# A change to a kernel

A Trainium2 kernel in raw Bass. Each change is traced through the code before it is run; then its result is given, and at the end why.

## The inputs

From the reference program:

~~~python
kernel_name = 'mk_xattn_seq_d4_seqx_r4_3f62eb'
~~~

The reference program's inputs, by name, type and shape:

~~~text
x: float32 [8, 512, 256]
ctx_768: float32 [8, 64, 192]
L0_xattn_Wq1: float32 [256, 1024]
L0_xattn_Wk1: float32 [256, 1024]
L0_xattn_Wv1: float32 [256, 1024]
L0_xattn_Wo1: float32 [1024, 256]
L0_xattn_bo1: float32 [256]
L0_xattn_Wq2: float32 [256, 1024]
L0_xattn_Wk2: float32 [192, 1024]
L0_xattn_Wv2: float32 [192, 1024]
L0_xattn_Wo2: float32 [1024, 256]
L0_xattn_bo2: float32 [256]
L0_xattn_Wp: float32 [256, 2048]
L0_xattn_bp: float32 [2048]
L0_xattn_W2: float32 [1024, 256]
L0_xattn_b2: float32 [256]
L0_xattn_g1: float32 [256]
L0_xattn_be1: float32 [256]
L0_xattn_g2: float32 [256]
L0_xattn_be2: float32 [256]
L0_xattn_g3: float32 [256]
L0_xattn_be3: float32 [256]
L1_xattn_pre_w1: float32 [192, 256]
L1_xattn_pre_w2: float32 [256, 256]
L1_xattn_norm_w: float32 [4, 256]
L1_xattn_in_proj_w: float32 [4, 1024, 256]
L1_xattn_conv_w: float32 [4, 512, 4]
L1_xattn_conv_b: float32 [4, 512]
L1_xattn_x_proj_w: float32 [4, 48, 512]
L1_xattn_dt_proj_w: float32 [4, 512, 16]
L1_xattn_dt_proj_b: float32 [4, 512]
L1_xattn_A_log: float32 [4, 512, 16]
L1_xattn_D_param: float32 [4, 512]
L1_xattn_out_proj_w: float32 [4, 256, 512]
L1_xattn_final_norm_w: float32 [256]
L2_xattn_ln1_w: float32 [256]
L2_xattn_ln1_b: float32 [256]
L2_xattn_ln2_w: float32 [192]
L2_xattn_ln2_b: float32 [192]
L2_xattn_ln3_w: float32 [256]
L2_xattn_ln3_b: float32 [256]
L2_xattn_Wq: float32 [256, 256]
L2_xattn_Wkv: float32 [192, 512]
L2_xattn_Wproj: float32 [256, 256]
L2_xattn_bproj: float32 [256]
L2_xattn_W1: float32 [256, 1024]
L2_xattn_b1: float32 [1024]
L2_xattn_W2: float32 [1024, 256]
L2_xattn_b2: float32 [256]
L3_xattn_Wq: float32 [256, 256]
L3_xattn_bq: float32 [256]
L3_xattn_Wk: float32 [256, 192]
L3_xattn_bk: float32 [256]
L3_xattn_Wv: float32 [256, 192]
L3_xattn_bv: float32 [256]
L3_xattn_Wd: float32 [256, 256]
L3_xattn_bd: float32 [256]
L3_xattn_g_q: float32 [256]
L3_xattn_be_q: float32 [256]
L3_xattn_g_kv: float32 [192]
L3_xattn_be_kv: float32 [192]
~~~

## The kernel

This version passes the check below. Parts that the changes do not touch are left out, as marked.

~~~python
from contextlib import ExitStack
import concourse.bass as bass
from concourse import mybir
F32 = mybir.dt.float32
ALU = mybir.AluOpType
ACT = mybir.ActivationFunctionType
AX = mybir.AxisListType
P = 128
B, T, D, DC = 8, 512, 256, 192
PRE, S1 = 64, 576
KD = D // P
M = 64
# ... lines 13 to 34 left out
        self.before, self.n = 0, n
# ... lines 36 to 40 left out
        self.before, self.n = i * share + start, 0
class Core:
    def __init__(self, nc, ctx, dram):
# ... lines 44 to 56 left out
        self.one = sb("one", [P, KI])
# ... lines 58 to 71 left out
        at = VEC[name][0] + j
# ... lines 73 to 86 left out
        self.v_full, self.v_free = core.sem(f"{stage}_v_full"), core.sem(f"{stage}_v_free")
# ... lines 88 to 95 left out
    for at, src in parts:
# ... lines 97 to 126 left out
def norm_scale_dve(e, core, nm, ln, s_done, rows, centred, std, out, g):
    e.wait_ge(ln.s_free, s_done)
    for k, r in enumerate(rows):
        last = e.scalar_tensor_tensor(out=out[0:r, k, :], in0=centred[0:r, k, :], scalar=core.v(g, k)[0:r, :],
                                      in1=std[0:r, :], op0=ALU.mult, op1=ALU.mult)
# ... lines 132 to 155 left out
    norm_scale_dve(e, core, nm, ln, S(), [r for r, _ in x], centred, std, out, g)
# ... lines 157 to 167 left out
def self_attention(core):
    at = 0
    normed, at = core.area(at, KD, T)
    centred, at = core.area(at, KD, T)
    squared, at = core.area(at, KD, T)
    std, at = core.area(at, T)
    q, at = core.area(at, 8, T)
    k_, at = core.area(at, 8, T)
    v_, at = core.area(at, 4, INNER)
    probs, at = core.area(at, 4, 2, T)
    probsT, at = core.area(at, 2, 4, T)
    nmax, at = core.area(at, 4, 2)
    sums, at = core.area(at, 4, 2)
    rsum, at = core.area(at, 4, 2)
    wq, wk, wv, wo = (wview(core, 0, 2048 * j, 2 if j < 3 else 8, INNER if j < 3 else D) for j in range(4))
    ln, nm = Lanes(core, "self"), Norm(core, "self")
# ... lines 184 to 200 left out
    with core.nc.Block() as block:
# ... lines 202 to 328 left out
        def _(e):
# ... lines 330 to 338 left out
            def body(b, more):
                V.round(b, V_SHARE, V_BEGIN)
                for m in range(0, 8, 2):
                    e.wait_ge(ln.v_full, V(1))
                    e.tensor_scalar(q[:, m, :], core.lane_v, DH0 ** -0.5, None, ALU.mult).then_inc(ln.v_free, 1)
# ... lines 344 to 363 left out
                for h in range(H0 + LAG):
# ... lines 365 to 391 left out
                    if more and g == VARIANCE_HEAD + 1:
                        e.wait_ge(nm.rstd, 2 * b + 3)
                        for k in range(KD):
                            last = e.scalar_tensor_tensor(out=normed[:, k, :], in0=centred[:, k, :], scalar=core.v("g1", k),
                                                          in1=core.lane_s, op0=ALU.mult, op1=ALU.mult)
# ... lines 397 to 479 left out
        def _(e):
            for b in range(B):
                for n in range(H0 * UNITS):
                    slot = n % (2 * UNITS)
                    e.wait_ge(rsum_ready, b * (H0 * UNITS) + (n + 1))
                    e.tensor_tensor(probs[:, slot], probs[:, slot], rsum[:, slot, :].unsqueeze(2).to_broadcast([P, 2, T]), ALU.mult) \
# ... lines 486 to 488 left out
def cross_attention_0(core):
    heads, width, side = H0, DH0, 1
    tiles, chunks = INNER // P, INNER // P
    at = 0
    normed, at = core.area(at, 2, KD, T)
    squared, at = core.area(at, KD, T)
    std, at = core.area(at, T)
    probs, at = core.area(at, QT, heads * M)
    probsT, at = core.area(at, chunks, T)
    rowmax, at = core.area(at, QT, heads)
    rowsum, at = core.area(at, QT, heads)
    folded, at = core.area(at, 3, 8, B * M)
# ... lines 501 to 512 left out
    ln, nm = Lanes(core, name), Norm(core, name)
# ... lines 514 to 534 left out
    S = in_turn([("var", 0)] + [(what, b + d) for b in range(B + 1) for what, d in (("var", 1), ("out1", -1)) if 0 <= b + d < B])
# ... lines 536 to 566 left out
    with core.nc.Block() as block:
# ... lines 568 to 596 left out
        def _(e):
            def scale(b):
                s_lane_read(e, ("var", b))
                own = normed[:, b % 2]
                e.tensor_tensor(own, own, std.unsqueeze(1).to_broadcast([P, KD, T]), ALU.mult).then_inc(nm.scaled, 1)
            scale(0)
            for n in range(TILES):
# ... lines 604 to 606 left out
                e.tensor_tensor(view, view, rowsum[:, t, :].unsqueeze(2).to_broadcast([P, heads, M]), ALU.mult).then_inc(p_ready, 1)
# ... lines 608 to 711 left out
        def _(e):
# ... lines 713 to 728 left out
            for i in range(FOLDED_K, MADE, 2):
                room(e, i)
                e.tensor_scalar(destination(i), source(i), width ** -0.5, None, ALU.mult).then_inc(copied[0], 1)
# ... lines 732 to 804 left out
def feed_forward(core, name, side, w1, w2, norm, b1, b2, gated, prefetch, beside=None, opening=None):
    at = 0
    normed, at = core.area(at, KD, T)
    centred, at = core.area(at, KD, T)
    squared, at = core.area(at, KD, T)
    std, at = core.area(at, T)
    hidden, at = core.area(at, 8, T)
    gate, at = core.area(at, 2, T)
    ln, nm = Lanes(core, name), Norm(core, name)
# ... lines 814 to 823 left out
    before = lambda lane, i: sum(which == lane for which, _ in groups[:i])
# ... lines 825 to 828 left out
    with core.nc.Block() as block:
# ... lines 830 to 887 left out
        def _(e):
# ... lines 889 to 894 left out
            def body(b, more):
                V.round(b, V_SHARE, 1)
                S.round(b, S_SHARE, 1)
                for i, (which, m) in enumerate(groups):
# ... lines 899 to 906 left out
                    if gated:
                        e.wait_ge(ln.s_free, S())
                        e.scalar_tensor_tensor(out=hidden[:, m, :], in0=bank(i), scalar=core.v(b1, m), in1=gate[:, m % 2, :],
                                               op0=ALU.add, op1=ALU.mult).then_inc(ln.v_free, 1)
# ... lines 911 to 961 left out
        self.core, self.hidden = core, hidden
# ... lines 963 to 966 left out
        core = self.core
# ... lines 968 to 992 left out
        _, at = core.area(0, 4 * KD * T)
        self.context, at = core.area(at, 2, B * M)
        self.ctx_squared, at = core.area(at, 2, B * M)
        self.ctx_std, at = core.area(at, B * M)
        self.k_all, at = core.area(at, KD, B * M)
        self.v_all, at = core.area(at, B // 2, D)
        self.kblk, at = core.area(at, 2, KD, 8 * M)
# ... lines 1000 to 1033 left out
def cross_attention_2(core):
# ... lines 1035 to 1037 left out
    at = 0
    normed, at = core.area(at, KD, T)
    centred, at = core.area(at, 2, KD, T)
    squared, at = core.area(at, KD, T)
    at = two.end
    std, at = core.area(at, T)
    q, at = core.area(at, tiles, T)
    mixed, at = core.area(at, tiles, T)
    probs, at = core.area(at, QT, heads * M)
    probsT, at = core.area(at, chunks, T)
    rowmax, at = core.area(at, QT, heads)
    rowsum, at = core.area(at, QT, heads)
    kblk, vblk, wq, wo = two.kblk, two.vblk, two.wq, two.wo
    name = "cross2"
    ln, nm = Lanes(core, name), Norm(core, name)
# ... lines 1053 to 1069 left out
    S = in_turn([("var", 0), ("query", 0)] + [
        (what, b + d) for b in range(B + 1) for what, d in (("var", 1), ("mix", -1), ("query", 1)) if 0 <= b + d < B and (what, b + d) != ("var", 0)] + [("out1", B - 1)])
# ... lines 1072 to 1083 left out
    with core.nc.Block() as block:
# ... lines 1085 to 1100 left out
        def _(e):
            def scale(b):
                s_lane_read(e, ("var", b))
                e.tensor_tensor(normed, centred[:, b % 2], std.unsqueeze(1).to_broadcast([P, KD, T]), ALU.mult).then_inc(nm.scaled, 1)
            scale(0)
            for n in range(TILES):
# ... lines 1107 to 1111 left out
                e.tensor_tensor(view, view, rowsum[:, t, :].unsqueeze(2).to_broadcast([P, heads, M]), ALU.mult).then_inc(p_ready, 1)
# ... lines 1113 to 1301 left out
    core.second.w_count = core.w_count[0]
# ... lines 1303 to 1305 left out
def last_attention(core):
    at = 0
    centred, at = core.area(at, 4, KD, T)
    squared, at = core.area(at, 4, KD, T)
    square_sum, at = core.area(at, 4, T)
    kqg, vo, offset, bias = (core.third.kqg, core.third.vo, core.third.offset, core.third.bias)
    rstd, at = core.area(at, 2, 8)
    probs, at = core.area(at, 2, QT, 2 * M)
    probsT, at = core.area(at, T)
    rowmax, at = core.area(at, 8)
    rowsum, at = core.area(at, 8)
# ... lines 1317 to 1326 left out
    with core.nc.Block() as block:
# ... lines 1328 to 1391 left out
        def _(e):
# ... lines 1393 to 1398 left out
            def shift(p):
# ... lines 1400 to 1406 left out
                e.tensor_tensor(groups(own), groups(banks[:, p % 2, :]), spread(rstd[:, p % 2, :]), ALU.mult).then_inc(soft, 1)
# ... lines 1408 to 1414 left out
            def normalise(p):
# ... lines 1416 to 1421 left out
                e.tensor_tensor(own, own, rowsum.unsqueeze(2).to_broadcast([P, 8, M]), ALU.mult).then_inc(soft, 1)
# ... lines 1423 to 1496 left out
    at = FOLD_AT + layer % 2 * (TAPS * KD * DI + DI) + j * KD * DI
    return core.work[:, at:at + KD * DI].rearrange("p (k n) -> p k n", k=KD)
def fold_row(core, layer):
    at = FOLD_AT + layer % 2 * (TAPS * KD * DI + DI) + TAPS * KD * DI
# ... lines 1501 to 1508 left out
def fold_taps(e, core):
    for layer in range(LAYERS):
        raw, taps = fold_part(core, layer, TAPS - 1), [fold_part(core, layer, j) for j in range(TAPS - 1)]
        e.wait_ge(core.taps_raw[layer % 2], RAW_LOAD * (layer // 2 + 1))
        for tap in taps:
            e.tensor_tensor(tap[:, 1, :], raw[:, 1, :], tap[:, 0, :], ALU.mult).then_inc(core.taps_folded, 1)
        e.wait_ge(core.taps_folded, layer * 7 + 3)
        for tap in taps:
            e.tensor_tensor(tap[:, 0, :], raw[:, 0, :], tap[:, 0, :], ALU.mult).then_inc(core.taps_folded, 1)
        e.wait_ge(core.taps_folded, layer * 7 + 6)
        e.tensor_tensor(raw, raw, fold_row(core, layer).unsqueeze(1).to_broadcast([P, KD, DI]), ALU.mult).then_inc(core.taps_folded, 1)
def store_taps(e, core, layer):
    at = FOLD_AT + layer % 2 * (TAPS * KD * DI + DI)
# ... lines 1522 to 1537 left out
    core.first_loaded, core.middle_loaded = core.sem("first_loaded"), core.sem("middle_loaded")
    core.out_loaded, core.z_loaded = core.sem("out_loaded"), core.sem("z_loaded")
    core.taps_raw = [core.sem("taps_raw0"), core.sem("taps_raw1")]
    core.taps_folded, core.taps_stored = core.sem("taps_folded"), core.sem("taps_stored")
    core.taps = core.nc.dram_tensor("mamba_taps", (LAYERS, P, TAPS * KD * DI), F32, kind="Internal").ap()
# ... lines 1543 to 1559 left out
LANE_V = table("E3", "C", "H1", "H2", "F0", "E1")
# ... lines 1561 to 1564 left out
def v_at(N, name):
    return BEFORE_V[name] + 1 if N[1] == -2 else val(N, len(LANE_V), V_BASE + LANE_V[name] + 1)
# ... lines 1567 to 1572 left out
def mamba(core):
    at = 0
    ring, at = core.area(at, RING, 2, TC)
    dt_rep, at = core.area(at, 2, 2, TC)
    u_rep, at = core.area(at, 2, 2, TC)
    x, at = core.area(at, 2, KI, TC)
    z, at = core.area(at, 2, KI, TC)
    dt, at = core.area(at, KI, TC)
    u, at = core.area(at, KI, TC)
    normed, at = core.area(at, 2, KD, TC + TAPS - 1)
    xdbl, at = core.area(at, TC)
    state, at = core.area(at, UN)
    decay, at = core.area(at, UN)
    decay_next, at = core.area(at, UN)
    fold, at = core.area(at, 64)
    far, at = core.area(at, 2)
    tiny, at = core.area(at, 1)
    scrap, at = core.area(at, 24)
# ... lines 1591 to 1604 left out
    ln = Lanes(core, "mamba")
    S = lambda name: core.sem(f"mamba_{name}")
# ... lines 1607 to 1612 left out
    u_done, kept, saved = S("u_done"), S("kept"), S("saved")
# ... lines 1614 to 1637 left out
    def reset_of(c):
        return 64 * (c % CHUNKS) if c % CHUNKS < B else None
    E_AT = ((23, 25), (27, 28), (30, 31), (2, 3))
    G_AT, PE_B, PE_C, PE_H, PE_F = (10, 11), (6, 5), 7, (15, 19), (24, 21, 13, 29)
    def project_x(e, m, half, c, lane, nb, full):
        p = reset_of(c)
        for j in ((3, 2), (1, 0))[half]:
            d = TAPS - 1 - j
            for a, b in ([(0, TC)] if p is None or d == 0 else [(0, p), (p + d, TC)] if p else [(d, TC)]):
# ... lines 1647 to 1668 left out
        mm.then_inc(ln.v_full, 1)
    def late_pe(e, N, j, c, xi, nb, gone):
        if j == E_AT[3][0]:
            e.wait_ge(ln.v_free, v_before(N, "E3"))
        for half in range(2):
            if j == E_AT[3][half]:
                project_x(e, 3, half, c + 1, lane_v, nb, ln.v_full)
        if j == PE_B[1]:
            if N[1] >= 0:
                e.wait_ge(gated, gated_at(previous(N), KI - 1))
            if N[1] >= 0:
                e.matmul(ybank[1], core.ident[:], chunk(c + CHUNKS - 1)[:, 1, :], start=True, stop=False)
                for k in range(KI):
                    mm = e.matmul(ybank[1], out_w[:, k, P:D], gone[:, k, :], start=False, stop=(k == KI - 1))
            else:
                mm = e.matmul(ybank[1][:, 0:2], core.ident[:], core.ident[:, 0:2], start=True, stop=True)
            mm.then_inc(y_full, 1)
        if j == PE_B[0]:
            e.wait_ge(ln.s_free, s_before(N, "B0"))
            if N[1] >= 0:
                e.matmul(lane_s, core.ident[:], chunk(c + CHUNKS - 1)[:, 0, :], start=True, stop=False)
                for k in range(KI):
                    mm = e.matmul(lane_s, out_w[:, k, 0:P], gone[:, k, :], start=False, stop=(k == KI - 1))
            else:
                mm = e.matmul(lane_s[:, 0:2], core.ident[:], core.ident[:, 0:2], start=True, stop=True)
            mm.then_inc(ln.s_full, 1)
        if j == G_AT[0]:
            e.wait_ge(ln.s_free, s_before(N, "G"))
            e.wait_ge(silu, val(N, 2, 4))
        if j in G_AT:
            for k in (0, 1) if j == G_AT[0] else (2, 3):
                mm = e.matmul(lane_s[0:48, :], x_w[:, k, :], xi[:, k, :], start=(k == 0), stop=(k == KI - 1))
            if j == G_AT[1]:
                mm.then_inc(ln.s_full, 1)
        for pair in range(2):
            if j == PE_H[pair]:
                project_dt(e, N, pair)
        if j == PE_F[2]:
            if N[1] >= 0:
                e.wait_ge(gated, gated_at(N, 0))
            project_z(e, N, 2, ybank[0], nb).then_inc(y_full, 1)
        if j == PE_F[1]:
            if N[1] >= 0:
                e.wait_ge(gated, gated_at(N, 1))
            else:
                e.wait_ge(y_added, 1)
            project_z(e, N, 1, ybank[1], nb).then_inc(y_full, 1)
        if j == PE_F[0]:
            e.wait_ge(ln.v_free, v_before(N, "F0"))
            project_z(e, N, 0, lane_v, nb).then_inc(ln.v_full, 1)
        if j == PE_F[3]:
            if N[1] >= 0:
                e.wait_ge(gated, gated_at(N, 2))
            else:
                e.wait_ge(y_free, 1)
            project_z(e, N, 3, ybank[0], nb).then_inc(y_full, 1)
    def early_pe(e, N, j, c, nb):
        if j == PE_C:
            mean_pe(e, N, nb)
        if j == E_AT[0][0]:
            e.wait_ge(ln.s_free, s_before(N, "E0"))
            e.wait_ge(ln.v_free, v_at(N, "C"))
        if j == E_AT[1][0]:
            e.wait_ge(ln.v_free, v_before(N, "E1"))
        if j == E_AT[2][0]:
            e.wait_ge(ln.s_free, s_before(N, "E2"))
        for half in range(2):
            if j == E_AT[0][half]:
                project_x(e, 0, half, c + 2, lane_s, nb, ln.s_full)
            if j == E_AT[1][half]:
                project_x(e, 1, half, c + 2, lane_v, nb, ln.v_full)
            if j == E_AT[2][half]:
                project_x(e, 2, half, c + 2, lane_s, nb, ln.s_full)
    def y_start(e, N, k, xi):
        if k == 0:
            e.wait_ge(y_free, y_free_at(N, "F3"))
        if k == 1:
            e.wait_ge(y_added, early_at(N, -1))
        if k == 2:
            e.wait_ge(y_free, y_free_at(N, "F2"))
# ... lines 1749 to 1755 stand in the diff
            for s in range(2):
                e.wait_ge(rep_in[s], rep_at(N, 2 * pair))
        ts, tv = ((0, 1), (3, 2))[pair]
        e.wait_ge(ln.s_full, s_at(N, f"H{ts}"))
        e.activation(dt[:, ts, :], lane_s, ACT.Softplus, bias=lv("dt_b", ts)).then_inc(ln.s_free, 1)
        e.wait_ge(ln.v_full, v_at(N, f"H{tv}"))
        e.activation(dt[:, tv, :], lane_v, ACT.Softplus, bias=lv("dt_b", tv)).then_inc(ln.v_free, 1)
    def slots_free(e, N, n, j):
        M, j = (N, j - 2) if j >= 2 else (previous(N), PAIRS_N + j - 2)
        m = n if M[1] == N[1] else n - 1
        if N[1] >= 0 and by_pool(j):
            e.wait_ge(scanned, scanned_at(M, 2 * j + 1))
            e.activation(state[:, 2 * j:2 * j + 2], ring_pair(m, j)[:, :, TC - 1], ACT.Copy).then_inc(kept, 1)
        elif N[1] >= 0:
            s = slot_of(2 * j)
            e.wait_ge(prod_d, prod_d_at(M, j))
            e.activation(state[:, 2 * j:2 * j + 2], banks[:, s:s + 2, TC - 1], ACT.Copy).then_inc(saved, 1)
            e.wait_ge(saved, saved_at(M, j))
    RESIDUAL = (19, 18)
    def residual(e, N, m, c):
        xc = chunk(c + CHUNKS - 1)[:, m, :] if N[1] >= 0 else scrap[:, 18 + 2 * m:20 + 2 * m]
        if m == 0:
            e.wait_ge(ln.s_full, s_at(N, "B0"))
            e.activation(xc, lane_s if N[1] >= 0 else lane_s[:, 0:2], ACT.Copy).then_inc(ln.s_free, 1)
        else:
            e.wait_ge(y_full, y_at(N, "B1"))
            e.activation(xc, ybank[1] if N[1] >= 0 else ybank[1][:, 0:2], ACT.Copy).then_inc(y_added, 1)
    def late_act(e, N, n, i, c, xi, zi, zn):
        if i == F_OUT[3] and N[1] >= 0:
            e.wait_ge(y_full, y_at(previous(N), "F3"))
            e.activation(zn[:, 3, :], ybank[0], ACT.Copy).then_inc(y_free, 1)
        if i == E_OUT[1]:
            e.wait_ge(ln.v_full, v_at(previous(N), "E1"))
            e.activation(xi[:, 1, :], lane_v, ACT.Identity, bias=lv("conv_b", 1)).then_inc(ln.v_free, 1)
        if i == E_OUT[2]:
            e.wait_ge(ln.s_full, s_at(previous(N), "E2"))
            e.activation(xi[:, 2, :], lane_s, ACT.Identity, bias=lv("conv_b", 2)).then_inc(ln.s_free, 1)
        if i == E_OUT[3]:
            e.wait_ge(ln.v_full, v_at(N, "E3"))
            e.activation(xi[:, 3, :], lane_v, ACT.Identity, bias=lv("conv_b", 3)).then_inc(ln.v_free, 1)
        if i == SILU_AT[1]:
            if N[1] >= 0:
                e.wait_ge(y_free, y_free_at(N, "F3"))
                e.wait_ge(ln.v_free, v_at(previous(N), "F0"))
            else:
                e.wait_ge(cleared, 1)
            e.activation(zn, zn, ACT.Silu).then_inc(silu, 1)
            e.preload_act_table_set("natural_log_exp_and_others")
        if i == SILU_AT[0]:
            e.wait_ge(ln.v_free, v_at(N, "E3"))
            e.wait_ge(ln.s_free, s_at(previous(N), "E2"))
            e.activation(xi, xi, ACT.Silu).then_inc(silu, 1)
            e.preload_act_table_set("natural_log_exp_and_others")
        for m in range(KD):
            if i == RESIDUAL[m]:
                residual(e, N, m, c)
        if i == G_OUT:
            e.wait_ge(ln.s_full, s_at(N, "G"))
            if N[1] >= 0:
                e.wait_ge(bc_stored, val(N, 16, 16))
            e.activation(xdbl[0:48, :], lane_s[0:48, :], ACT.Copy).then_inc(ln.s_free, 1)
        for pair in range(2):
            if i == H_OUT[pair]:
                e.preload_act_table_set("softplus")
                soft_plus(e, N, pair)
                e.preload_act_table_set("natural_log_exp_and_others")
        if i == F_OUT[2]:
            e.wait_ge(y_full, y_at(N, "F2"))
            e.activation(zi[:, 2, :], ybank[0], ACT.Copy).then_inc(y_free, 1)
        if i == F_OUT[1]:
            e.wait_ge(y_full, y_at(N, "F1"))
            e.activation(zi[:, 1, :], ybank[1], ACT.Copy).then_inc(y_free, 1)
# ... lines 1828 to 1834 stand in the diff
                e.activation(nb[:, :, 0:TAPS - 1], nb_before[:, :, TC:], ACT.Copy)
            e.activation(nb[:, :, TAPS - 1:], chunk(c + 2), ACT.Square).then_inc(squared_ready, 1)
        if i == RSTD_AT[0]:
            e.wait_ge(ln.v_full, v_at(N, "C"))
            e.activation(lane_v, lane_v, ACT.Ln, bias=core.eps[:]).then_inc(rstd, 1)
        if i == RSTD_AT[1]:
            e.wait_ge(rstd, val(N, 2, 5))
            e.activation(lane_v, lane_v, ACT.Exp, scale=-0.5).then_inc(rstd, 1)
        if i == E_OUT[0]:
            e.wait_ge(ln.s_full, s_at(N, "E0"))
            e.activation(xe[:, 0, :], lane_s, ACT.Identity, bias=lv("conv_b", 0)).then_inc(ln.s_free, 1)
    def early_dve(e, N, i, c, nb):
        if i == SCALE_AT:
            e.wait_ge(rstd, val(N, 2, 6))
        if i in (SCALE_AT, SCALE_AT + 1):
            k = i - SCALE_AT
            last = e.scalar_tensor_tensor(out=nb[:, k, TAPS - 1:], in0=chunk(c + 2)[:, k, :], scalar=lv("norm", k), in1=lane_v,
                                          op0=ALU.mult, op1=ALU.mult)
            if k == 1:
                last.then_inc(ln.v_free, 1)
    def gate(e, N, k, zi):
        e.wait_ge(summed, summed_at(N, SP_ * (k + 1) - 1))
        if k == 0:
            e.wait_ge(silu, val(N, 2, 3))
        e.tensor_tensor(zi[:, k, :], ybank[k % 2], zi[:, k, :], ALU.mult).then_inc(gated, 1)
    def times_c(e, N, n, j, h):
        i = 2 * j + h
        last = e.tensor_tensor(ring_pair(n, j)[:, h, :], banks[:, slot_of(i), :], bc[:, j % SP_, 1, :], ALU.mult)
        if h == 1:
            last.then_inc(prod_d, 1)
    def next_decay_act(e):
        e.activation(decay_next, layer_vec(core, "A_log", "A_log"), ACT.Exp).then_inc(decay_exp, 1)
    def bound_decay(e):
        e.tensor_tensor(decay_next, decay_next, tiny.to_broadcast([P, UN]), ALU.add).then_inc(decay_ready, 1)
    def times_x(e, N, pair, xi, c):
# ... lines 1870 to 1879 stand in the diff
    def spread_dt(e, k):
        s = k % 2
        for h in range(2):
            for q in range(2):
                e.dma_start(dt_rep[64 * q:64 * q + 64, s, h, :], dt[64 * h:64 * h + 64, k, :]).then_inc(rep_in[s], 16)
    def spread_u(e, k):
        s = k % 2
        for h in range(2):
            for q in range(2):
                e.dma_start(u_rep[64 * q:64 * q + 64, s, h, :], u[64 * h:64 * h + 64, k, :]).then_inc(rep_in[s], 16)
    def store_bc(e, N, b):
        e.wait_ge(ln.s_free, s_at(N, "G"))
        e.dma_start(scratch[b].rearrange("c s t -> (c s) t"), xdbl[DTR:DTR + 2 * DS, :]).then_inc(bc_stored, 16)
    def load_bc(e, N, a, q, b):
        e.dma_start(bc[64 * q:64 * q + 64, a, :, :], scratch[b][:, 2 * a + q, :].partition_broadcast(64)).then_inc(bc_ready[a // 2], 16)
    with core.nc.Block() as block:
        @block.sync
        def _(e):
            store_bc(e, (0, -1), 0)
            e.wait_ge(bc_stored, 16)
            for a in range(2):
                for q in range(2):
                    load_bc(e, (0, -1), a, q, 0)
            e.wait_ge(u_done, u_done_at((0, -1), 0, 2))
            spread_dt(e, 0)
            spread_u(e, 0)
            for a in range(2, SP_):
                for q in range(2):
                    load_bc(e, (0, -1), a, q, 0)
            e.wait_ge(u_done, KI)
            for l in range(LAYERS // 2):
                for j in range(BODIES):
                    N, c = (l, j), j % CHUNKS
                    layer = l * 2 + j // CHUNKS
                    after = (l * 2 + 2) % LAYERS if j >= CHUNKS else l * 2 + 1
                    e.wait_ge(summed, summed_at(previous(N), PAIRS_N - 1))
                    spread_dt(e, 1)
                    spread_u(e, 1)
                    if c == CHUNKS - 1:
                        load_z(e, core, after)
                    e.wait_ge(scanned, scanned_at(N, 15))
                    spread_dt(e, 2)
                    spread_u(e, 2)
                    if c == CHUNKS - 2:
                        load_first(e, core, after)
                    store_bc(e, N, (j + 1) % 2)
                    e.wait_ge(scanned, scanned_at(N, 31))
                    spread_dt(e, 3)
                    e.wait_ge(bc_stored, val(N, 16, 32))
                    spread_u(e, 3)
                    if c == 0:
                        load_out(e, core, layer)
                    e.wait_ge(u_done, u_done_at(N, 0, 2))
                    spread_u(e, 0)
                    e.wait_ge(scanned, scanned_at(N, 47))
                    spread_dt(e, 0)
                    if c == CHUNKS - 2:
                        load_middle(e, core, after)
                    for a in range(SP_):
                        pair = 3 * SP_ + a
                        if by_pool(pair):
                            e.wait_ge(prod_q, prod_q_at(N, pair))
                        else:
                            e.wait_ge(prod_d, prod_d_at(N, pair))
                        load_bc(e, N, a, 0, (j + 1) % 2)
                        load_bc(e, N, a, 1, (j + 1) % 2)
            for a in range(SP_ // 2):
                e.wait_ge(bc_ready[a], 64 * (STEPS + 1))
            e.wait_ge(rep_in[0], 128 * (2 * STEPS + 1))
            e.wait_ge(rep_in[1], 128 * 2 * STEPS)
            e.wait_ge(core.first_loaded, FIRST_LOAD * (LAYERS + 1))
            e.wait_ge(core.z_loaded, Z_LOAD * (LAYERS + 1))
            e.wait_ge(core.middle_loaded, MIDDLE_LOAD * (LAYERS + 1))
            e.wait_ge(core.out_loaded, OUT_LOAD * (LAYERS + 1))
        @block.tensor
        def _(e):
            e.wait_ge(set_up, SET_UP)
            e.wait_ge(core.first_loaded, FIRST_LOAD)
            for j in range(PAIRS_N):
                early_pe(e, (0, -2), j, -2, normed[:, 0])
            e.wait_ge(core.z_loaded, Z_LOAD)
            e.wait_ge(core.middle_loaded, MIDDLE_LOAD)
            e.wait_ge(core.out_loaded, OUT_LOAD)
            for j in range(PAIRS_N):
                late_pe(e, (0, -1), j, -1, x[:, 0], normed[:, 0], z[:, 0])
                early_pe(e, (0, -1), j, -1, normed[:, 1])
            e.wait_ge(silu, 1)
            e.matmul(ybank[1], core.ident[:], z[:, 1, 0, :], start=True, stop=True).then_inc(summed, 1)
            for l in range(LAYERS // 2):
                for n in range(BODIES):
                    N, c = (l, n), n % CHUNKS
                    layer = l * 2 + n // CHUNKS
                    for j in range(PAIRS_N):
                        k, a = j // SP_, j % SP_
                        if a == 0:
                            if c == 0 and j == 0:
                                e.wait_ge(diag_ready, layer + 1)
                            y_start(e, N, k, x[:, n % 2])
                        if c == CHUNKS - 2 and j == E_AT[0][0]:
                            e.wait_ge(core.first_loaded, layer * FIRST_LOAD + 2 * FIRST_LOAD)
                        if c == CHUNKS - 1 and j == G_AT[0]:
                            e.wait_ge(core.middle_loaded, layer * MIDDLE_LOAD + 2 * MIDDLE_LOAD)
                        if c == CHUNKS - 1 and j == min(PE_F):
                            e.wait_ge(core.z_loaded, layer * Z_LOAD + 2 * Z_LOAD)
                        if c == 1 and j == min(PE_B):
                            e.wait_ge(core.out_loaded, layer * OUT_LOAD + 2 * OUT_LOAD)
                        late_pe(e, N, j, c, x[:, (n + 1) % 2], normed[:, (n + 1) % 2], z[:, (n + 1) % 2])
                        early_pe(e, N, j, c, normed[:, n % 2])
                        if by_pool(j):
                            e.wait_ge(prod_q, prod_q_at(N, j))
                        else:
                            e.wait_ge(prod_d, prod_d_at(N, j))
                        for h in range(2):
                            mm = e.matmul(ybank[k % 2][64 * h:64 * h + 64, :], fold, ring_pair(n, j)[:, h, :], start=False, stop=(a == SP_ - 1))
                        mm.then_inc(summed, 1)
            N = (LAYERS // 2, 0)
            e.wait_ge(gated, gated_at(previous(N), KI - 1))
            for m in range(KD):
                for k in range(KI):
                    mm = e.matmul(lanes[1 - m], out_w[:, k, m * P:(m + 1) * P], z[:, (BODIES - 1) % 2, k, :], start=(k == 0), stop=(k == KI - 1))
                mm.then_inc((ln.s_full, ln.v_full)[m], 1)
        @block.vector
        def _(e):
            e.memset(state, 0.0).then_inc(set_up, 1)
            e.memset(scrap[:, 18:22], 0.0)
            e.memset(far, FAR).then_inc(set_up, 1)
            e.memset(tiny, TINY).then_inc(set_up, 1)
            e.tensor_tensor(fold, core.ident[:, 0:64], core.ident[:, 64:128], ALU.add).then_inc(set_up, 1)
            e.memset(scrap[:, 1:2], 0.0).then_inc(prod_d, 1)
            e.memset(scrap[:, 2:3], 0.0).then_inc(prod_d, 1)
            e.memset(scrap[:, 3:4], 0.0).then_inc(gated, 1)
            for i in range(RING - 1):
                e.memset(scrap[:, 4 + i:5 + i], 0.0).then_inc(summed, 1)
            e.wait_ge(core.first_loaded, FIRST_LOAD)
            for i in range(UN):
                early_dve(e, (0, -2), i, -2, normed[:, 0])
            for i in range(UN):
                early_dve(e, (0, -1), i, -1, normed[:, 1])
            for l in range(LAYERS // 2):
                for n in range(BODIES):
                    N, c = (l, n), n % CHUNKS
                    layer = l * 2 + n // CHUNKS
                    for i in range(UN):
                        j, h = i // 2, i % 2
                        k, a = j // SP_, j % SP_
                        if c == CHUNKS - 2 and i == SCALE_AT:
# ... lines 2026 to 2032 stand in the diff
                        if h == 0:
                            e.wait_ge(fed, fed_at(N, j))
                        e.wait_ge(da_full, da_full_at(N, i))
                        da, ub = banks[:, slot_of(i), :], ring_pair(n, j)[:, h, :]
                        e.tensor_tensor_scan(ub if by_pool(j) else da, da, ub, state[:, i:i + 1], ALU.mult, ALU.add).then_inc(scanned, 1)
                        if h == 0 and j > 0 and not by_pool(j - 1):
                            e.wait_ge(scanned, scanned_at(N, i - 1))
                            times_c(e, N, n, j - 1, 1)
                        if h == 1 and not by_pool(j):
                            e.wait_ge(scanned, scanned_at(N, i - 1))
                            times_c(e, N, n, j, 0)
                        if h == 1 and j == PAIRS_N - 1 and not by_pool(j):
                            e.wait_ge(scanned, scanned_at(N, i))
                            times_c(e, N, n, j, 1)
            N = (LAYERS // 2, 0)
            gate(e, previous(N), KI - 1, z[:, (BODIES - 1) % 2])
            for m in range(KD):
                e.wait_ge((ln.s_full, ln.v_full)[m], (s_at(previous(N), "E2"), v_at(previous(N), "E1"))[m] + 1)
                xc = chunk(CHUNKS - 1)[:, m, :]
                e.tensor_tensor(xc, xc, lanes[1 - m], ALU.add)
        @block.scalar
        def _(e):
            e.preload_act_table_set("natural_log_exp_and_others")
            e.wait_ge(set_up, SET_UP)
            e.wait_ge(core.middle_loaded, MIDDLE_LOAD)
            next_decay_act(e)
            for i in range(UN):
                early_act(e, (0, -2), i, -2, x[:, 0], normed[:, 0], normed[:, 1])
            for i in range(UN):
                late_act(e, (0, -1), -1, i, -1, x[:, 0], z[:, 0], z[:, 1])
                early_act(e, (0, -1), i, -1, x[:, 1], normed[:, 1], normed[:, 0])
            for l in range(LAYERS // 2):
                for n in range(BODIES):
                    N, c = (l, n), n % CHUNKS
                    layer = l * 2 + n // CHUNKS
                    if c == 0:
                        e.wait_ge(da_full, da_full_at(previous(N), UN - 1))
                        e.wait_ge(decay_ready, layer + 1)
                        e.activation(decay, decay_next, ACT.Copy, scale=-1.0).then_inc(decay_set, 1)
                        e.wait_ge(decay_set, layer + 1)
                    for i in range(UN):
                        j, h = i // 2, i % 2
                        k, a = j // SP_, j % SP_
                        if i % 16 == 0:
                            e.wait_ge(rep_in[k % 2], rep_at(N, k))
                        if h == 0:
                            slots_free(e, N, n, j)
                        f = (2 * k + h) * SP_ + a
                        e.activation(banks[:, slot_of(i), :], dt_rep[:, k % 2, h, :], ACT.Exp, scale=decay[:, f:f + 1]).then_inc(da_full, 1)
                        if c == CHUNKS - 1 and i == H_OUT[0]:
                            e.wait_ge(core.middle_loaded, layer * MIDDLE_LOAD + 2 * MIDDLE_LOAD)
                        if c == CHUNKS - 2 and i == E_OUT[0]:
                            e.wait_ge(core.first_loaded, layer * FIRST_LOAD + 2 * FIRST_LOAD)
                        late_act(e, N, n, i, c, x[:, (n + 1) % 2], z[:, (n + 1) % 2], z[:, n % 2])
                        early_act(e, N, i, c, x[:, n % 2], normed[:, n % 2], normed[:, (n + 1) % 2])
                        if c == CHUNKS - 1 and i == 41:
                            next_decay_act(e)
        @block.gpsimd
        def _(e):
            e.memset(z, 0.0).then_inc(cleared, 1)
            e.wait_ge(set_up, SET_UP)
            e.memset(scrap[:, 11:12], 0.0).then_inc(fed, 1)
            e.wait_ge(core.middle_loaded, MIDDLE_LOAD)
            build_diag(e)
            e.wait_ge(decay_exp, 1)
            bound_decay(e)
            for pair in range(2):
                times_x(e, (0, -1), pair, x[:, 0], 0)
            for l in range(LAYERS // 2):
                for n in range(BODIES):
                    N, c = (l, n), n % CHUNKS
                    layer = l * 2 + n // CHUNKS
                    for j in range(PAIRS_N):
                        k, a = j // SP_, j % SP_
                        if k == 0:
                            e.wait_ge(bc_ready[a // 2], val(N, 64, 64))
                        if a == 0:
                            e.wait_ge(rep_in[k % 2], rep_at(N, k))
                        e.wait_ge(summed, val(N, PAIRS_N, j + 1))
                        e.tensor_tensor(ring_pair(n, j), u_rep[:, k % 2], bc[:, a, 0, :].unsqueeze(1).to_broadcast([P, 2, TC]), ALU.mult) \
                            .then_inc(fed, 1)
                        q = j - BEHIND
                        if q >= 0 and by_pool(q):
                            e.wait_ge(kept, prod_q_at(N, q))
                            e.tensor_tensor(ring_pair(n, q), ring_pair(n, q), bc[:, q % SP_, 1, :].unsqueeze(1).to_broadcast([P, 2, TC]), ALU.mult) \
# ... lines 2118 to 2127 left out
def final_norm(core):
    two, last = Second(core), Third(core)
    core.second, core.third = two, last
# ... lines 2131 to 2136 left out
    with core.nc.Block() as block:
# ... lines 2138 to 2272 left out
        def _(e):
            def scale(b):
                e.wait_ge(rooted, b + 1)
                for k in range(KD):
                    x = core.X[:, k, b, PRE:S1]
                    done = e.scalar_tensor_tensor(out=x, in0=x, scalar=core.v("final", k), in1=lane(b), op0=ALU.mult, op1=ALU.mult)
# ... lines 2279 to 2283 left out
            ones = core.one[:, 0:1].to_broadcast([P, P])
            for k in range(KD):
                e.tensor_scalar(last.beq_rep[:, k, :], ones, core.v("beq", k), None, ALU.mult)
                e.tensor_scalar(last.bq_rep[:, k, :], ones, core.v("bq", k), None, ALU.mult)
# ... lines 2288 to 2291 left out
            for to, gain, ready in ((last.context, "gkv", last.dve), (two.context, "l2w", two.ctx_dve)):
                for k, r in CTX_ROWS:
                    done = e.scalar_tensor_tensor(out=to[0:r, k, :], in0=two.context[0:r, k, :], scalar=core.v(gain, k)[0:r, :],
                                                  in1=two.ctx_std[0:r, :], op0=ALU.mult, op1=ALU.mult)
# ... lines 2296 to 2310 left out
            for m in range(KD):
                e.wait_ge(last.act, MADE_ACT["q0"] + m)
                e.tensor_scalar(last.kqg[:, m, :], last.kq[:, m, :], core.v("gq", m), None, ALU.mult).then_inc(last.dve, 1)
# ... lines 2314 to 2321 left out
def start(core):
    d = core.dram
    c_ready = core.const_ready
    with core.nc.Block() as block:
# ... lines 2326 to 2331 left out
        def _(e):
# ... lines 2333 to 2336 left out
            e.memset(core.one[:], 1.0).then_inc(c_ready, 1)
# ... lines 2338 to 2342 left out
def build(nc, dram, out):
    with ExitStack() as ctx:
        core = Core(nc, ctx, dram)
        core.out = out
        start(core)
        for stage in STAGES:
            first = len(core.taken)
            stage(core)
            if stage is mamba:
# ... lines 2352 to 2401 left out
~~~

## The check

Each version is built for the chip and then run in the instruction-level simulator with its race detector on. The run must end, and the outputs must be finite and agree with the reference within bounds. A version can fail by a data race, a semaphore race, a deadlock, NaN or inf, wrong values, a read of memory that it has not written, or a refusal by the build. The simulator fills memory that was never written with NaN and refuses most reads of bytes that still belong to an earlier tile. The race detector takes semaphore waits and drains, with what follows from them, as order. Queue order serves between TensorE's matmuls and transposes, except in the row-tile case below; on another engine it does not order a compute instruction's write after an earlier compute instruction's read, whatever the distance. It also counts as data races, when nothing orders them, two engines on one PSUM bank and 32-partition quadrant, reads included; two matmuls from different row tiles of one tiling mode into one bank and quadrant; and two Pool instructions in which different Q7 cores both read or both write the same 16 partitions, the cores being counted from each operand's start partition. A wait on an engine's compute instruction covers its earlier compute instructions. Most reads of SBUF or PSUM bytes last written under another tensor's name are refused, padding included.

## Change 1, to the kernel above

~~~diff
--- before.py
+++ after.py
@@ -1749,7 +1749,9 @@
         if k == 3:
             e.wait_ge(y_free, y_free_at(N, "F1"))
         e.matmul(ybank[k % 2], diag[:, k, :], xi[:, k, :], start=True, stop=False)
-    E_OUT, G_OUT, F_OUT, SILU_AT = (59, 3, 9, 13), 29, (55, 49, 33, 1), (15, 7)
+    E_OUT, G_OUT, F_OUT = (59, 3, 9, 15), 29, (55, 49, 33, 1)
+    SILU_AT = (21, 5)
+    GATE_AT = (21, 37, 55)
     H_OUT = (37, 45)
     def soft_plus(e, N, pair):
         if N[1] >= 0:
@@ -1828,7 +1830,7 @@
         if i == F_OUT[0]:
             e.wait_ge(ln.v_full, v_at(N, "F0"))
             e.activation(zi[:, 0, :], lane_v, ACT.Copy).then_inc(ln.v_free, 1)
-    SQUARE_AT, RSTD_AT, SCALE_AT = 5, (21, 23), 26
+    SQUARE_AT, RSTD_AT, SCALE_AT = 5, (23, 24), 26
     def early_act(e, N, i, c, xe, nb, nb_before):
         if i == SQUARE_AT:
             if N[1] != -2:
@@ -1870,10 +1872,12 @@
         e.wait_ge(ln.s_free, s_at(N, ("H0", "H3")[pair]))
         e.wait_ge(ln.v_free, v_at(N, ("H1", "H2")[pair]))
         at = slice(2 * pair, 2 * pair + 2)
-        e.tensor_tensor(u[:, at, :], dt[:, at, :], xi[:, at, :], ALU.mult).then_inc(u_done, 1)
+        p = reset_of(c)
+        e.tensor_tensor(u[:, at, :], dt[:, at, :], xi[:, at, :], ALU.mult).then_inc(u_done, 2 if p is None else 1)
+        if p is None:
+            return
         e.wait_ge(u_done, u_done_at(N, pair, 1))
-        p = reset_of(c)
-        e.tensor_tensor(scrap[:, 12:14] if p is None else dt[:, at, p], far, core.one[:, 0:2], ALU.mult).then_inc(u_done, 1)
+        e.tensor_tensor(dt[:, at, p], far, core.one[:, 0:2], ALU.mult).then_inc(u_done, 1)
     def build_diag(e):
         e.tensor_tensor(diag, core.ident[:].unsqueeze(1).to_broadcast([P, KI, P]),
                         layer_vec(core, "D", "D").unsqueeze(2).to_broadcast([P, KI, P]), ALU.mult).then_inc(diag_ready, 1)
@@ -2026,7 +2030,7 @@
                             e.wait_ge(core.first_loaded, layer * FIRST_LOAD + 2 * FIRST_LOAD)
                         early_dve(e, N, i, c, normed[:, n % 2])
                         for f in range(KI - 1):
-                            if i == 16 * (f + 1) + 7:
+                            if i == GATE_AT[f]:
                                 gate(e, N, f, z[:, n % 2])
                         if i == 7:
                             gate(e, previous(N), KI - 1, z[:, (n + 1) % 2])
~~~

### Trace

1. Hunks in order.
 - Constants: `E_OUT[3]` 13→15; `SILU_AT` (15, 7)→(21, 5), so the silu of xi moves to i=21 and that of zn to i=5. New `GATE_AT = (21, 37, 55)`. This touches x, z, lane_v and the semaphores `ln.v_free`, `silu`, `gated`.
 - `RSTD_AT` (21, 23)→(23, 24): the Ln and Exp on lane_v, semaphore `rstd`.
 - `times_x`: when `p is None`, one product increments `u_done` by 2 and returns. The self-wait and the dummy write to `scrap[:, 12:14]` go. Otherwise both instructions stay.
 - DVE loop: gates f=0,1,2 run at i=21,37,55 instead of 23,39,55.

2. Does the zn silu at i=5 come before its data? Slices 0, 1 and 2 of that z buffer are copied at i=55, 49 and 33 of the preceding body, and slice 3 at i=1 of this one. In the code `F_OUT[3]` stands first in `late_act`, and the silu waits `y_free_at(N, "F3")` and `v_at(previous(N), "F0")`. Both increments are issued earlier on ACT (i=1, and i=55 before). In body (0,-1) the other branch waits `cleared`, and z[:,1] is the Pool memset. At i=5 `early_act` also issues the Square, into normed, after it. No conflict of buffers.

3. The xi silu at i=21 follows `E_OUT` slices 0 (i=59 of the preceding body), 1 (i=3), 2 (i=9) and 3 (i=15). Its waits name E3 and E2; the wait on E3 at i=15 covers ACT's earlier instructions, so slices 0 and 1 are included. The increment order on `silu` is still z first, x second. Thus `val(N, 2, 3)` in `gate` and `val(N, 2, 4)` in `late_pe` keep their meanings, and body -1's `wait_ge(silu, 1)` still means z[:,1].

4. Can PE j=10, waiting for ACT i=21, form a cycle? G already needed B0's residual copy at ACT i=19, so the added distance is two positions. ACT i=20 calls `slots_free` with j=10, which looks at pair 8: scans 16, 17, and, if DVE-made, `prod_d(8)`, completed at DVE i=18. Scan 18 needs fed(9), which needs `summed` raised by ten counts. The initial counts are RING-1 memsets plus one matmul, that is RING, so it needs only 10-RING sums of this body. PE entering j=10 has summed pairs 0 to 9. Nothing there needs PE past j=10.

5. E3 now at i=15: PE's j=7 mean, which goes to lane_v as C, has to follow E3 in `LANE_V` order (the body of `mean_pe` is left out). ACT i=15 is in pair 7, whose slot looks at pair 5; that needs DVE no later than i=12 and no sum past 7. The mean is therefore reachable.

6. Norm path: the silu at i=21 is followed by the preload of `natural_log_exp_and_others`, and Ln runs at i=23, Exp at i=24. Per the Trainium skill's ScalarE page that set has both functions. Exp waits `val(N, 2, 5)`, Ln's own increment, and DVE i=26 waits `val(N, 2, 6)`. Could DVE i=26 wait for an ACT that waits for DVE? ACT i=24 has j=12 and looks at pair 10: scan 21, or `prod_d(10)`, whose second half is issued at DVE i=22. Both precede i=26. The Ln waits for C, made by PE at j=7. In the prologue bodies ACT issues no decay Exps, and the same semaphore order holds.

7. Gate 0 at DVE i=21 waits `summed_at(N, 7)`, taking SP_=8 from `16 * (f + 1)` units of two. If pair 7 is DVE-made, `times_c(7, 1)` was issued at i=16. If Pool-made, it needs `kept` for pair 7, which ACT issues at i=18 from `slots_free` after scan 15, plus Pool's step 7+BEHIND. That step's feed needs 8+BEHIND-RING sums, at most 7 if BEHIND<RING, and no scan. BEHIND and RING are left out, but BEHIND≥RING would have blocked the unchanged loop too. PE j=7 further needs ACT i=15 (step 5). So no cycle with DVE stopped at i=21.

8. Gate 1 at DVE i=37 waits for sum 15. PE on the way needs gated 0 at j=13 (DVE 21), the silu at j=10, and at j=15 `project_dt`, which uses lane_s after G (ACT i=29) and lane_v after C (DVE i=27). If pair 15 is DVE-made, its product ends at i=32. If Pool-made, `kept` comes at ACT i=34; ACT first passes `F_OUT[2]` at i=33, fed by PE j=13.
 Could Pool meet `times_x` first in the left-out lines? Pair 0 needs ACT i=37 and pair 18's slot, hence pair 16, finished by DVE i=34; its H0/H1 come from PE j=15 before the sum. That still closes. Pair 1 needs ACT i=45, hence pair 20, scanned at DVE 41 at the earliest; placed ahead of sum 15, it would have stopped the old gate at 39 as well.

9. Bank conflicts of the moved gates: gate 0 reads ybank[0]; the next PE write there is F2 at j=13, behind `wait_ge(e gated_at(N, 0))` in effect, namely `e.wait_ge(gated, gated_at(N, 0))`. Gate 1 reads ybank[1]; F1 at j=21 waits `gated_at(N, 1)`. ACT's residual read of ybank[1] at i=18 precedes `y_start` k=1 through `y_added`. Gate 2 is not moved. z is multiplied only after silu count 3, waited for at k=0, and DVE's later gates inherit that.

10. `times_x`: who needs the first of the two counts? The only printed wait with 1 is Pool's own `u_done_at(N, pair, 1)`, kept on the non-None path. Sync waits `u_done_at(N, 0, 2)` and, at the start, KI=4. The prologue passes c=0: `reset_of(0)` is 0, which is not None, so both instructions still run and give 4. Where `p` is None each pair still adds 2, now on completion of the product, so a count of 2 means u has landed.
 For pair 1, sync's `spread_u(2)` stands behind `scanned_at(N, 15)`; that scan waits for a feed issued on Pool after the product, which a wait covers. No order came only from the removed dummy.

11. The removed self-wait also kept the next Pool instruction back. What follows works on the ring or the other half of u; each feed waits for `summed`, and Pool products wait for `kept`. The reads of dt and xi are covered by `rep_in` before ACT's next softplus: `rep_at(N, 2 * pair)`. scrap columns 12 and 13 have no printed reader.

12. Is an increment of 2 on a compute instruction acceptable? The Trainium skill's quick reference says compute semaphores go by 1, contrasted with 16 for DMA. Every printed engine increment here is 1. `then_inc` takes an amount, and nothing printed shows a check refusing 2 on an engine; this remains the open risk of the build.

13. Semaphores shared by engines: `v_free` is raised by ACT for E3, by DVE for C, then by ACT for H1. E3 (i=15) precedes C through PE's mean and lane_v's chain, and C precedes H1 through `project_dt`. The moves keep that order. `u_done` has only Pool as its raiser.

14. Weighing: no cycle, bank conflict or stale read follows from the printed lines. The riskiest new access is gate 0's earlier read of ybank[0], closed by `e.wait_ge(summed, summed_at(N, SP_ * (k + 1) - 1))`. The remaining doubt is the increment by 2 and the left-out helper constants. The forecast is that the version should pass.

Verdict before the run: it passes the check (chance of passing: 82 in 100).

### Result

The version failed with a data race.

~~~text
RaceCondition: Single-core race (core 0)
WRITE(weights1) without proper synchronization with prior op READ(weights1) which is PE instruction #6375, but this WRITE is only synchronized with PE instructions through #6372. The current op is SDMA packets on HWDGE queue of SP (qSPDynamicHW) engines 0,1,2,3,4,5,6,7,8,9,10,11,12,13,14,15 (#471 on engine 0).
Prior Instruction I-16888 :  PE Matmult out=[dt.float32@banks_set+3072:[[4096, 128], [1, 512]]] in=[dt.float32@work_set+22530:[[25728, 128], [1, 512]], dt.float32@weights1_set+2432:[[8192, 128], [1, 128]]] start_tensor_calc=False stop_tensor_calc=False tile_size=(128, 128) tile_position=(0, 0) 
Current Instruction I-13441 :  SP DMACopy out=[dt.float32@weights1_set:[[8192, 128], [1, 4096]]] in=[dt.float32@mamba_taps_set+524288:[[4096, 128], [1, 4096]]] queue=qSPDynamicHW mode=Copy oob_is_err=True cce_op=AluOpType.bypass single_packet=False ant_dge_precooked=True  update:S[first_loaded]+=16
~~~

## Trying a fix

The message sets a write of `weights1` by SP's DMA, `first_loaded` += 16, against PE read #6375; the write is ordered only behind PE #6372. Source offset 524288 is 128 * 4096, layer 1 of `mamba_taps`, so this is `load_first` in body `CHUNKS - 2`. It stands behind `scanned_at(N, 15)`. The late reads of the old taps there are `project_x` for m=3 at PE j=2 and 3. Scan 15 waits for the decay Exp of i=15. At `E_OUT[3]` = 13 the wait `v_at(N, "E3")` preceded that Exp; at 15 `late_act` runs after it, so the chain is lost. A repair must place the E3 wait and copy before Exp 15. Position 14 does, and also covers the copy's `conv_b` read, likely reloaded by `load_first`; waiting on `v_full` in SP would not.

~~~diff
--- before.py
+++ after.py
@@ -1750,5 +1750,5 @@
             e.wait_ge(y_free, y_free_at(N, "F1"))
         e.matmul(ybank[k % 2], diag[:, k, :], xi[:, k, :], start=True, stop=False)
-    E_OUT, G_OUT, F_OUT = (59, 3, 9, 15), 29, (55, 49, 33, 1)
+    E_OUT, G_OUT, F_OUT = (59, 3, 9, 14), 29, (55, 49, 33, 1)
     SILU_AT = (21, 5)
     GATE_AT = (21, 37, 55)
~~~

At i=14 the E3 copy waits for both PE halves before ACT issues Exp 15, so `scanned_at(N, 15)` again puts `load_first` after them. No semaphore count changes. ACT then waits one position earlier than in the failing version but later than in the passing one, and PE j=3 needs nothing of ACT i=15, so a deadlock is unlikely. The remaining risk is a second race from the moved silus, gates or shortened `times_x`, hidden by the first. Chance of passing: 88 in 100.

The patched version passed the check.

The run confirms that the E3 copy at i=14, ahead of Exp 15, closes the race on `weights1`; the patched version was not run on a chip. The patch cures the fault and gives up one position of the E3 move from 13 to 15. Position 13 would serve too. The try's "must" is too strong: a wait in SP on `ln.v_free` for `v_at(N, "E3")`, ahead of `load_first`, would give the same order. The wider cover of `conv_b` rests on the left-out `load_first`, a guess; no run tested the moved silus or the gates alone.

## Why change 1 failed

The rule: a DMA write needs semaphore waits or drains, or what follows from them, to order it after the last read by a compute instruction of the bytes that it replaces. The message applies it, and the Trainium skill's overview calls unsynchronised concurrent access to one memory a real hazard. Before the change the chain was borrowed: ACT's wait for `v_at(N, "E3")` stood ahead of the Exp that scan 15 needs. On a chip the load could put new weights under E3; that is not run.

The trace in hindsight. No step visited the sync engine's `load_first`, the place of the fault. Step 5 moved E3 to i=15 and asked only whether the mean stayed reachable. It did not ask who had relied on E3 at 13. Step 10 quotes `scanned_at(N, 15)` for `spread_u(2)`, yet does not read on to the load under the same wait. Step 14's list of cycle, bank conflict and stale read leaves out the overwrite, so its forecast of a pass was wrong.

Besides the Exp, scan 15 has one other route to PE instructions of the same body: `fed`, through `summed`. The message's operand at `work_set+22530` fits `normed[:, 0]` starting at column 22528, which the areas of `mamba` give with RING=6; RING=8 would overrun the row of 25728. Pair 7's feed then needs only the sums of pairs 0 and 1 of the current body, which PE issues before E3 at j=2. That route gives no order either, if the left-out `val` counts as step 4 takes it.

Step 9 garbles a quotation; the line is `e.wait_ge(gated, gated_at(N, 0))`. Step 12's doubt about the increment of 2 is no fault here: the patched version keeps that line and passed.

To carry over. When a wait moves later in an engine's stream, list each semaphore increment it used to precede and check every access, by a DMA or by an engine, that takes its order from those increments.
